# Second row sort rewritten as an odd-even merge network shared by VectorE and ScalarE

A Trainium2 kernel in raw Bass, reviewed for correctness before it was run.

## The reference

~~~python
import numpy as np
import jax
import jax.numpy as jnp
def _softmax(x, axis=-1):
    return jax.nn.softmax(x, axis=axis)
def _gelu(x):
    return jax.nn.gelu(x, approximate=True)
def _silu(x):
    return jax.nn.silu(x)
def _sigmoid(x):
    return jax.nn.sigmoid(x)
def _layernorm(x, axis=-1, eps=1e-05):
    m = jnp.mean(x, axis=axis, keepdims=True)
    v = jnp.var(x, axis=axis, keepdims=True)
    return (x - m) / jnp.sqrt(v + eps)
def _scatter_add(tgt, idx, src, axis=0):
    return tgt.at[idx].add(src)
def _segment_sum(src, seg, n):
    return jax.ops.segment_sum(src, seg, n)
kernel_name = 'mk_gnn_preln_d1_gnn_r8_a946c1'
def setup_inputs(seed: int=0):
    np.random.seed(seed)
    _w = jnp.asarray
    def _rec_inputs():
        import jax
        import jax.numpy as jnp
        _gk = jax.random.key(seed)
        x = -0.0002117 + 1 * jax.random.normal(jax.random.fold_in(_gk, 1), (12500, 256), jnp.float32)
        _s = jax.random.randint(jax.random.fold_in(_gk, 2), (100000,), 0, 12500, jnp.int32)
        _d = jax.random.randint(jax.random.fold_in(_gk, 3), (100000,), 0, 12500, jnp.int32)
        _loop = jnp.arange(12500, dtype=jnp.int32)
        src = jnp.concatenate([_s, _d, _loop])
        dst = jnp.concatenate([_d, _s, _loop])
        _o = jnp.argsort(dst, stable=True)
        src = src[_o]
        dst = dst[_o]
        return (x, src, dst)
    x, src, dst = _rec_inputs()
    def _L0_gnn_setup():
        import jax, jax.numpy as jnp
        import numpy as np
        N = 12500
        E = 200000
        D = 256
        BN_EPS = 1e-05
        def _batchnorm(x, gamma, beta):
            mu = jnp.mean(x, axis=0)
            var = jnp.var(x, axis=0)
            return (x - mu) * jax.lax.rsqrt(var + BN_EPS) * gamma + beta
        def _gin_conv(x, src, dst, n, W1, b1, gamma, beta, W2, b2):
            agg = jax.ops.segment_sum(x[src], dst, num_segments=n)
            h = x + agg
            h = jax.nn.relu(_batchnorm(h @ W1 + b1, gamma, beta))
            return jax.nn.relu(h @ W2 + b2)
        key = jax.random.key(seed)
        ks = jax.random.split(key, 8)
        x = jax.random.normal(ks[0], (N, D), dtype=jnp.float32)
        edge_index = jax.random.randint(ks[1], (2, E), 0, N, dtype=jnp.int64)
        s = 0.02
        inp = {'x': x, 'edge_index': edge_index, 'g0': jnp.ones((D,), jnp.float32), 'b0': jnp.zeros((D,), jnp.float32), 'W1a': jax.random.normal(ks[2], (D, D), jnp.float32) * s, 'b1a': jnp.zeros((D,), jnp.float32), 'g1': jnp.ones((D,), jnp.float32), 'bt1': jnp.zeros((D,), jnp.float32), 'W1b': jax.random.normal(ks[3], (D, D), jnp.float32) * s, 'b1b': jnp.zeros((D,), jnp.float32), 'W2a': jax.random.normal(ks[4], (D, D), jnp.float32) * s, 'b2a': jnp.zeros((D,), jnp.float32), 'g2': jnp.ones((D,), jnp.float32), 'bt2': jnp.zeros((D,), jnp.float32), 'W2b': jax.random.normal(ks[5], (D, D), jnp.float32) * s, 'b2b': jnp.zeros((D,), jnp.float32)}
        return inp
    _L0_gnn_all = _L0_gnn_setup()
    _L0_gnn_in = {k: v for k, v in _L0_gnn_all.items() if k in ('g0', 'b0', 'W1a', 'b1a', 'g1', 'bt1', 'W1b', 'b1b', 'W2a', 'b2a', 'g2', 'bt2', 'W2b', 'b2b')}
    del _L0_gnn_all
    return {'x': x, 'src': src, 'dst': dst, 'L0_gnn_g0': _L0_gnn_in['g0'], 'L0_gnn_b0': _L0_gnn_in['b0'], 'L0_gnn_W1a': _L0_gnn_in['W1a'], 'L0_gnn_b1a': _L0_gnn_in['b1a'], 'L0_gnn_g1': _L0_gnn_in['g1'], 'L0_gnn_bt1': _L0_gnn_in['bt1'], 'L0_gnn_W1b': _L0_gnn_in['W1b'], 'L0_gnn_b1b': _L0_gnn_in['b1b'], 'L0_gnn_W2a': _L0_gnn_in['W2a'], 'L0_gnn_b2a': _L0_gnn_in['b2a'], 'L0_gnn_g2': _L0_gnn_in['g2'], 'L0_gnn_bt2': _L0_gnn_in['bt2'], 'L0_gnn_W2b': _L0_gnn_in['W2b'], 'L0_gnn_b2b': _L0_gnn_in['b2b']}
def reference(x, src, dst, L0_gnn_g0, L0_gnn_b0, L0_gnn_W1a, L0_gnn_b1a, L0_gnn_g1, L0_gnn_bt1, L0_gnn_W1b, L0_gnn_b1b, L0_gnn_W2a, L0_gnn_b2a, L0_gnn_g2, L0_gnn_bt2, L0_gnn_W2b, L0_gnn_b2b):
    import jax
    import jax.numpy as jnp
    def _L0_gnn_ref(x, edge_index, g0, b0, W1a, b1a, g1, bt1, W1b, b1b, W2a, b2a, g2, bt2, W2b, b2b):
        import jax, jax.numpy as jnp
        import numpy as np
        N = 12500
        E = 200000
        D = 256
        BN_EPS = 1e-05
        def _batchnorm(x, gamma, beta):
            mu = jnp.mean(x, axis=0)
            var = jnp.var(x, axis=0)
            return (x - mu) * jax.lax.rsqrt(var + BN_EPS) * gamma + beta
        def _gin_conv(x, src, dst, n, W1, b1, gamma, beta, W2, b2):
            agg = jax.ops.segment_sum(x[src], dst, num_segments=n)
            h = x + agg
            h = jax.nn.relu(_batchnorm(h @ W1 + b1, gamma, beta))
            return jax.nn.relu(h @ W2 + b2)
        n = x.shape[0]
        src, dst = (edge_index[0], edge_index[1])
        h = _batchnorm(x, g0, b0)
        h = _gin_conv(h, src, dst, n, W1a, b1a, g1, bt1, W1b, b1b)
        h = jax.nn.relu(h)
        h = _gin_conv(h, src, dst, n, W2a, b2a, g2, bt2, W2b, b2b)
        return jax.nn.relu(h)
    edge_index = jnp.stack([src, dst])
    h = jnp.maximum(_layernorm(x, axis=-1), 0.0)
    x = x + _L0_gnn_ref(h, edge_index, L0_gnn_g0, L0_gnn_b0, L0_gnn_W1a, L0_gnn_b1a, L0_gnn_g1, L0_gnn_bt1, L0_gnn_W1b, L0_gnn_b1b, L0_gnn_W2a, L0_gnn_b2a, L0_gnn_g2, L0_gnn_bt2, L0_gnn_W2b, L0_gnn_b2b)
    return x
_drawn_inputs = setup_inputs
def setup_inputs(seed=0):
    import zlib
    import numpy as np
    out = dict(_drawn_inputs(seed))
    spreads = {'L0_gnn_g0': (1.0, 0.2),
     'L0_gnn_b0': (0.0, 0.636),
     'L0_gnn_b1a': (0.0, 2.0),
     'L0_gnn_g1': (1.0, 0.536),
     'L0_gnn_bt1': (0.0, 0.516),
     'L0_gnn_b1b': (0.0, 0.1),
     'L0_gnn_b2a': (0.0, 2.0),
     'L0_gnn_g2': (1.0, 0.2),
     'L0_gnn_bt2': (0.0, 0.532),
     'L0_gnn_b2b': (0.0, 0.1)}
    factors = {}
    for name, (base, spread) in spreads.items():
        noise = np.random.default_rng([zlib.crc32(name.encode()), seed]).standard_normal(out[name].shape)
        drawn = base * np.exp(spread * noise) if base else spread * noise
        out[name] = jnp.asarray(drawn.astype(out[name].dtype))
    for name, factor in factors.items():
        out[name] = (out[name] * factor).astype(out[name].dtype)
    return out
~~~

## The kernel before

This version passed the check below.

Parts that the change does not touch are left out, as marked.

~~~python
import math
from contextlib import ExitStack
from itertools import islice
import concourse.bass as bass
from concourse import mybir
P = 128
N = 12500
D = 256
E = 212500
KC = D // P
LN_EPS = 1e-5
BN_EPS = 1e-5
NB = (N + P - 1) // P
NPAD = NB * P
LAST = N - (NB - 1) * P
CH = 7
NCH = NB // CH
LB = NCH // 2
NPAIR = NB // 2
PB = 4
DP = 260
PITCH = NB + 2
NPOS = P * PITCH
STRIDES = (4, 5)
TABLE = (1 + len(STRIDES)) * NPOS + 8
LR = 1932
NR = (E + LR - 1) // LR
TAIL = E - (NR - 1) * LR
SORT = 2048
GIVEN = 16 * P
RAW = GIVEN // P
ROWS_OF = [4, 4, 3, 2, 2, 2, 1, 1, 1]
T = len(ROWS_OF)
NT = T * NR
PAIRED = {0: (2, 3), 1: (2, 3), 2: (1, 2), 4: (0, 1), 5: (0, 1), 3: (1,)}
CODED = list(PAIRED)
HOT_AT = {0: 0, 1: 2, 2: 4, 4: 6, 5: 8, 3: 10}
FIRST_AT = {0: 11, 1: 12, 2: 13, 3: 14, 6: 15, 7: 16, 8: 17}
UNITS = 18
PRODUCTS = [([(0, FIRST_AT[t])] if t in FIRST_AT else []) + [(d, HOT_AT[t] + i) for i, d in enumerate(PAIRED.get(t, ()))]
            for t in range(T)]
LAST_PAIRED = max(CODED) + 1
SINGLE = 7
PAIR = 5
SLOT_OVER = [(2 * P, -2.0 ** (32 * 6 - 127)), (3 * P, -2.0 ** (32 * 3 - 127)), (LAST_PAIRED * P, 2.0 ** (32 * 6 - 127))]
SLOT_UNDER = [(2 * P - 1, -2.0 ** (32 * 3 - 127)), (4 * P - 1, 0.0)]
UP = 512
PAD_SRC = 1000 * P + P - 1
SRC_CAP = 13500
REMOVED = float(2 ** 22)
DROPPED = float(2 ** 126)
WHOLE = 1.5 * 2 ** 23
LN_VAR_AT = (12, 47)
LN_REST_AT = (20, 50)
NODES_PER_ROW = LR * N / E
NODE_TOL = 60
LEAST = [g * NODES_PER_ROW - NODE_TOL for g in range(NR)]
BLOCK_END = [max(g for g in range(NR) if LEAST[g] < P * (b + 1)) for b in range(NB)]
BLOCKS_AFTER = [[b for b in range(NB) if BLOCK_END[b] == g] for g in range(NR)]
BLOCKS_REACHED = [min(NB, int(LEAST[g] + 2 * NODE_TOL) // P + 2) for g in range(NR)]
TWICE = 18
ONLY_PAIRS = range(LAST_PAIRED)
ONLY_SINGLES = range(LAST_PAIRED, T)
STORED_FIRST = 3
COPIES_BESIDE = 5
def tiles_of(layer, g):
    return ONLY_PAIRS if layer and g < TWICE else range(T)
TILES = ([(0, g, t) for g in range(NR) for t in range(T)]
         + [(1, g, t) for g in range(TWICE) for t in ONLY_SINGLES]
         + [(1, g, t) for g in range(NR) for t in tiles_of(1, g)])
NUMBER = {tile: k for k, tile in enumerate(TILES)}
# ... lines 72 to 75 left out
RING = 38
LANDINGS = 24
TILE_AT, TILE_BEFORE = [], []
# ... lines 79 to 89 left out
BN_EARLY = max(b for b in range(NB) if BLOCK_END[b - 1] + 4 <= NR - 4)
LAST_PIECES = [(0, 3), (3, 5), (5, 6), (6, 7)]
AT_ONCE = 4
TAKES = NR * RAW // AT_ONCE
QUARTER = 64
# ... lines 95 to 102 left out
ALU = mybir.AluOpType
ACT = mybir.ActivationFunctionType
def build(nc, x, src, dst, g0, b0, W1a, b1a, g1, bt1, W1b, b1b, W2a, b2a, g2, bt2, W2b, b2b, out):
    tables = [nc.dram_tensor(f"node_rows_{i}", (TABLE, DP), F32, kind="Internal").ap() for i in range(2)]
    layers = [(W1a, b1a, g1, bt1, W1b, b1b), (W2a, b2a, g2, bt2, W2b, b2b)]
    ctx = ExitStack()
    with ctx:
        def sb(name, shape, dt=F32):
            return ctx.enter_context(nc.sbuf_tensor(name, shape, dt))
        def pb(name, shape):
            return ctx.enter_context(nc.psum_tensor(name, shape, F32))
        def sem(name):
            return ctx.enter_context(nc.semaphore(name))
# ... lines 116 to 120 left out
        src_above = rows[:, 3 * GIVEN:3 * GIVEN + LR]
        temps = [rows[:, i * SORT:(i + 1) * SORT] for i in range(4)]
        temp_ints = [rows[:, :].bitcast(I32)[:, i * SORT:(i + 1) * SORT] for i in range(4)]
        gen_sums = rows[:, 0:NB * (QUARTER + 1)].rearrange("p (b f) -> p b f", f=QUARTER + 1)
        work = sb("work", [P, 3 * SORT])
        work_ints = work[:, :].bitcast(I32)
        keys, other, third = [work[:, i * SORT:(i + 1) * SORT] for i in range(3)]
        key_ints, other_ints, third_ints = [work_ints[:, i * SORT:(i + 1) * SORT] for i in range(3)]
        dst_int = third_ints[:, 0:GIVEN]
        src_int = other_ints[:, 0:GIVEN]
# ... lines 131 to 185 left out
        bn_shift = sb("bn_shift", [P, KC])
        bn_var = sb("bn_var", [P, KC])
        bn_root = sb("bn_root", [P, KC])
        bn_half = sb("bn_half", [P, KC])
        shift_row = sb("shift_row", [1, D])
        degree_row = sb("degree_row", [1, 2, P])
        agg_ps = [pb(f"agg_ps{i}", [P, 512]) for i in range(2)]
        tr_ps = [pb(f"tr_ps{i}", [P, 512]) for i in range(2)]
        lane_ps = pb("lane_ps", [P, 512])
        mm_ps = [pb(f"mm_ps{i}", [P, 512]) for i in range(2)]
        set_ps = pb("set_ps", [P, 512])
        pair_ps = tr_ps + mm_ps
        raw_ps = agg_ps + tr_ps + mm_ps + [set_ps, lane_ps]
        x_loaded = [sem(f"x_loaded{i}") for i in range(LB)]
        edges_loaded = sem("edges_loaded")
        consts_loaded = sem("consts_loaded")
        pool_consts = sem("pool_consts")
        pool_setup = sem("pool_setup")
        setup_done = sem("setup_done")
        setup_products = sem("setup_products")
        sort_step = sem("sort_step")
        checks_ready = sem("checks_ready")
        words_ready = sem("words_ready")
        lists_transposed = sem("lists_transposed")
        lists_ready = sem("lists_ready")
        raw_transposed = sem("raw_transposed")
        raw_taken = sem("raw_taken")
        walk_ready = sem("walk_ready")
        ln_summed = sem("ln_summed")
        ln_centred = sem("ln_centred")
        ln_squared = sem("ln_squared")
        bn_summed = sem("bn_summed")
        bn_centred = sem("bn_centred")
        newton_step = sem("newton_step")
        ln_measured = sem("ln_measured")
        ln_scaled = sem("ln_scaled")
        ln_rooted = sem("ln_rooted")
        bn_rooted = sem("bn_rooted")
        ln_ready = sem("ln_ready")
        h_ready = sem("h_ready")
        first_stored = sem("first_stored")
        table_stored = sem("table_stored")
        copies_stored = sem("copies_stored")
# ... lines 229 to 261 left out
        def block_of(b):
            return acc[:, bass.ds(b * DP, D)]
        def half_block(b, k):
            return acc[:, bass.ds(b * DP + k * P, P)]
        def chunk_of(c):
            return acc[:, c * (CH * DP):(c + 1) * (CH * DP)].rearrange("p (k f) -> p k f", f=DP)[:, :, 0:D]
        def dram_chunk(dram, c):
            return dram[c * (CH * P):(c + 1) * (CH * P), :].rearrange("(k p) f -> p k f", p=P)
        def short_chunk(dram, sbuf):
            first = (NCH - 1) * CH * P
            cut = first + (CH - 1) * P
            return ((dram[first:cut, :].rearrange("(k p) f -> p k f", p=P), sbuf[:, 0:CH - 1, :]),
                    (dram[cut:N, :], sbuf[0:LAST, CH - 1, :]))
        def x_slot(i):
            return rows[:, i * CH * D:(i + 1) * CH * D].rearrange("p (k f) -> p k f", f=D)
        def at(table, i):
            return table[0:1, bass.ds(i, 1)]
        def tile_rows(k, first, width):
            at_row = (TILE_AT[k] + first) * DP
            return rows[:, at_row:at_row + width]
        def landed(k):
            return 16 * (k // LANDINGS + 1)
        def last_landed(layer, i):
            return landed(max(k for k in range((layer + 1) * NT) if k % LANDINGS == i))
        def by_tile(of, tiles):
            return of[:, :].rearrange("p (g j) -> p j g", j=tiles)
        def bank_tiles(bank):
            return bank[:, :].rearrange("p (j g) -> p j g", g=P)[:, :, 0:NR]
        def places(table, b0, b1):
            return table[0:NPOS, :].rearrange("(p b) f -> p b f", b=PITCH)[:, b0:b1, :]
        def block_rows(b0, b1, step=1):
            return acc[:, :].rearrange("p (b f) -> p b f", f=DP)[:, b0:b1:step, :]
        def strided_places(table, b0, b1):
            for i, stride in enumerate(STRIDES):
                copy = table[(i + 1) * NPOS:(i + 2) * NPOS, :].rearrange("(r p j) f -> r p j f", r=stride, j=PITCH // stride)
                for r in range(stride):
                    first = b0 + (r - b0) % stride
                    n = len(range(first, b1, stride))
                    if n:
                        yield copy[r, :, first // stride:first // stride + n, :], block_rows(first, b1, stride)
        def spare_places(table):
            for b in range(NB, PITCH):
                yield places(table, b, b + 1), block_rows(NB, NB + 1)
                for i, stride in enumerate(STRIDES):
                    copy = table[(i + 1) * NPOS:(i + 2) * NPOS, :].rearrange("(r p j) f -> r p j f", r=stride, j=PITCH // stride)
                    yield copy[b % stride, :, b // stride:b // stride + 1, :], block_rows(NB, NB + 1)
            yield table[TABLE - 8:TABLE, :], acc[0:8, NB * DP:(NB + 1) * DP]
        EDGE_PIECES = ((0, 64), (64, NR - 1 - 64), (NR - 1, 1))
        EDGE_DMAS = 2 * len(EDGE_PIECES)
        CONST_DMAS = 6 + 8
        SPARE = sum(1 for _ in spare_places(tables[0]))
        COPY_DMAS = [sum(1 for _ in strided_places(tables[0], c * CH, (c + 1) * CH)) for c in range(NCH)]
        FIRST_DMAS = [16 * i * (STORED_FIRST + sum(COPY_DMAS[:STORED_FIRST])) for i in (1, 2)]
        TABLE_DMAS = [16 * (NCH - STORED_FIRST + 2 * SPARE), 16 * (2 * (NCH - STORED_FIRST) - 1 + len(LAST_PIECES) + 2 * SPARE)]
        COPIES_DMAS = [16 * i * sum(COPY_DMAS[STORED_FIRST:]) for i in (1, 2)]
        BN = 4
        POOL_LOADED = 5
        POOL_SETUP = 8
        SETUP_PLACES = 8
        SETUP_LANES = 23
        SRC_LIST = [(agg_ps[0], 0, 0, 4), (agg_ps[1], 0, 4, 8), (tr_ps[0], 0, 8, T)]
        LANE_LIST = [(tr_ps[0], 1, 8, T), (tr_ps[1], 0, 0, 4), (mm_ps[0], 0, 4, 8)]
        CODE_PLACES = [(set_ps, 0), (set_ps, 1), (set_ps, 2), (set_ps, 3), (mm_ps[1], 0), (mm_ps[1], 1)]
        def edge_rows(of, at, step, n, width):
            return bass.AP(of.tensor, of.offset + at, [[step, n], [1, width]])
        block = ctx.enter_context(nc.Block())
        @block.sync
        def _(sp):
            for c in range(2):
                sp.dma_start(chunk_of(c), dram_chunk(x, c)).then_inc(x_loaded[c], 16)
            sp.wait_ge(pool_consts, 1)
            for of, to, width in ((dst, dst_int, LR + 1), (src, src_int, LR)):
                for g, n in EDGE_PIECES:
                    width_of = width if g + n < NR else TAIL
                    sp.dma_start(to[g:g + n, 0:width_of], edge_rows(of, g * LR, LR, n, width_of)
                                 ).then_inc(edges_loaded, 16)
            for c in range(2, LB):
                sp.dma_start(chunk_of(c), dram_chunk(x, c)).then_inc(x_loaded[c], 16)
            for c in range(LB - 1):
                sp.wait_ge(x_loaded[c], 16)
                sp.dma_start(chunk_of(LB + c), dram_chunk(x, LB + c)).then_inc(x_loaded[c], 16)
            sp.wait_ge(x_loaded[LB - 1], 16)
            for dram, sbuf in short_chunk(x, chunk_of(NCH - 1)):
                sp.dma_start(sbuf, dram).then_inc(x_loaded[LB - 1], 16)
            sp.wait_ge(pool_consts, 2)
            for table in tables:
                for to, of in spare_places(table):
                    sp.dma_start(to, of).then_inc(table_stored, 16)
            def store_rows(t, c, done, count):
                sp.wait_ge(done, count)
                b0, b1 = c * CH, (c + 1) * CH
                sp.dma_start(places(tables[t], b0, b1), block_rows(b0, b1)
                             ).then_inc(first_stored if c < STORED_FIRST else table_stored, 16)
            def copies_of(t):
                for c in range(NCH):
                    for to, of in strided_places(tables[t], c * CH, (c + 1) * CH):
                        yield to, of, first_stored if c < STORED_FIRST else copies_stored
            def store_last_rows():
                for at_block, end in LAST_PIECES:
# ... lines 361 to 363 left out
            def store_last(dram, sbuf, stored, first):
                for at_block, end in LAST_PIECES:
                    sp.wait_ge(y_out, first + (NCH - 1) * CH + end)
                    rows_of = dram[((NCH - 1) * CH + at_block) * P:min(dram.shape[0], ((NCH - 1) * CH + end) * P), :]
                    if rows_of.shape[0] % P:
                        to, of = rows_of, sbuf[0:LAST, at_block, :]
# ... lines 370 to 408 left out
        def _(pool):
# ... lines 410 to 432 left out
            assert done == POOL_LOADED
            pool.wait_ge(pool_setup, done)
            setup(pool.tensor_tensor(node_steps, dst_rows[:, 0:LR], dst_rows[:, 1:LR + 1], ALU.subtract))
            setup(pool.tensor_tensor(src_above, src_rows[:, 0:LR], dst_rows[:, 0:LR], ALU.subtract))
            pool.wait_ge(pool_setup, done)
            setup(pool.tensor_tensor(keys[:, 0:LR], node_steps, node_steps, ALU.mult))
            assert done == POOL_SETUP
# ... lines 440 to 466 left out
        def _(pe):
# ... lines 468 to 510 left out
            def walk(layer):
# ... lines 512 to 581 left out
                with pe.If(pe.value_load(is_general[0:1, 0:1], min_val=0, max_val=1) == 1):
# ... lines 583 to 608 left out
                    pe.wait_ge(gen_summed, (layer + 1) * (D // QUARTER))
                    pe.sem_inc(tiles_done, 1)
                    for b in range(NB):
                        transpose_sum(b, b % 2)
# ... lines 613 to 627 left out
        def _(act):
            act.sem_inc(z_kept, 2)
            act.sem_inc(sum_taken, 2)
            def ln_sums(i, k):
                act.wait_ge(x_loaded[k], i * (32 if k == LB - 1 else 16) + 16)
                act.wait_ge(ln_squared, i * LB + max(k - 1, 0))
                first = (i * LB + k) * CH
                for b in range(first, first + CH):
# ... lines 636 to 648 left out
            def ln_root_of(i):
                half = slice(i * LB * CH, (i + 1) * LB * CH)
                act.wait_ge(ln_measured, i + 1)
                act.activation(ln_root[:, half], ln_var[:, half], ACT.Sqrt).then_inc(ln_rooted, 1)
            def normalize(i):
                act.wait_ge(ln_ready, i + 1)
# ... lines 655 to 676 left out
            for to, banks in ((src_raw, raw_ps[0:4]), (dst_raw, raw_ps[4:8])):
                for h in range(0, RAW, 4):
                    n = min(4, RAW - h)
                    ins = act.copy(by_tile(to, RAW)[:, h:h + n, :], bank_tiles(banks[h // 4])[:, 0:n, :])
            ins.then_inc(raw_taken, 1)
            ln_root_of(1)
            normalize(1)
            act.wait_ge(bn_summed, 1)
            for k, bank in enumerate((set_ps, agg_ps[1])):
                ins = act.activation(bn_less[:, k:k + 1], bank[:, 0:1], ACT.Copy, scale=-1.0 / N)
            ins.then_inc(bn_centred, 1)
            act.wait_ge(bn_centred, 1)
            for q in range(NPAIR):
                act.wait_ge(transposed, q + 1)
                if q == 0:
                    act.wait_ge(ln_squared, 2 * LB)
                if q >= 3:
                    act.wait_ge(pair_measured, q - 2)
                width = 2 * P if q < NPAIR - 1 else P + LAST
                for k in range(KC):
                    ins = act.activation(unread[2 * (q % 3) + k][:, 0:width], pair_ps[q % PB][:, k * 2 * P:k * 2 * P + width], ACT.Square,
                                         bias=bn_less[:, k:k + 1], accum_out=bn_square[:, k, q:q + 1])
                ins.then_inc(pair_measured, 1)
            act.wait_ge(lists_transposed, 1)
            for to, banks in ((src_all, SRC_LIST), (lane_all, LANE_LIST)):
                for bank, place, first, end in banks:
                    ins = act.copy(by_tile(to, T)[:, first:end, :], bank_tiles(bank)[:, place:place + end - first, :])
            ins.then_inc(lists_ready, 1)
            def add_self(layer):
                width = D + 1 if layer == 0 else D
                act.wait_ge(self_ready, 1)
                act.wait_ge(first_stored, FIRST_DMAS[layer])
                for b in range(NB):
                    if b == STORED_FIRST * CH:
                        act.wait_ge(table_stored, TABLE_DMAS[layer])
                        act.wait_ge(copies_stored, COPIES_DMAS[layer])
                    to = acc[:, b * DP:b * DP + width]
                    act.activation(to, to, ACT.Identity, scale=self_scale[:, 0:1]).then_inc(self_added, 1)
            def dense(layer):
                add_self(layer)
                if layer == 0:
                    bn_root_of(0)
                    act.wait_ge(consts_loaded, 16 * CONST_DMAS)
                bn_root_of(layer + 1)
                act.wait_ge(bn_step, (2 + layer) * BN)
# ... lines 722 to 730 left out
        def _(dve):
            dve.sem_inc(y_biased, 2)
            def inverse_root(stage, r, half, var, root, before, done):
                if stage == 0:
                    dve.reciprocal(r, root).then_inc(newton_step, 1)
                if stage == 1:
                    dve.wait_ge(newton_step, before + 1)
                    dve.scalar_tensor_tensor(half, var, -0.5, r, ALU.mult, ALU.mult).then_inc(newton_step, 1)
                if stage == 2:
                    dve.wait_ge(newton_step, before + 2)
                    dve.tensor_tensor(half, half, r, ALU.mult).then_inc(newton_step, 1)
                if stage == 3:
                    dve.wait_ge(newton_step, before + 3)
                    dve.scalar_tensor_tensor(r, half, 1.5, r, ALU.add, ALU.mult).then_inc(done, 1)
            def ln_half_of(i):
                return slice(i * LB * CH, (i + 1) * LB * CH)
            def ln_variances(i):
                dve.wait_ge(ln_squared, (i + 1) * LB)
                half = ln_half_of(i)
                dve.tensor_scalar(ln_var[:, half], ln_square[:, half], 1.0 / D, LN_EPS, ALU.mult, ALU.add).then_inc(ln_measured, 1)
            def ln_rest(i, stage):
                half = ln_half_of(i)
                if stage == 0:
                    dve.wait_ge(ln_rooted, i + 1)
                if stage < 4:
                    inverse_root(stage, ln_scale[:, half], ln_half[:, half], ln_var[:, half], ln_root[:, half], 3 * i, ln_scaled)
                if stage == 4:
                    dve.wait_ge(ln_scaled, i + 1)
                    dve.tensor_tensor(ln_bias[:, half], ln_less[:, half], ln_scale[:, half], ALU.mult).then_inc(ln_ready, 1)
            def ln_beside(n):
                for i in range(2):
                    if n == LN_VAR_AT[i]:
                        ln_variances(i)
                    if 0 <= n - LN_REST_AT[i] < 5:
                        ln_rest(i, n - LN_REST_AT[i])
            done = 0
            def setup(ins):
                nonlocal done
                ins.then_inc(setup_done, 1)
                done += 1
            first_dst = dst_rows[:, 0:1]
            dve.wait_ge(pool_setup, POOL_SETUP)
# ... lines 773 to 775 left out
            setup(dve.tensor_tensor(row_span[:, :], dst_rows[:, LR - 1:LR], first_dst, ALU.subtract))
            setup(dve.tensor_scalar(node_line[:, :], part_col[:, :], NODES_PER_ROW, float(N), ALU.mult, ALU.min))
            setup(dve.tensor_scalar(real_row[:, :], part_col[:, :], float(NR), None, ALU.is_lt))
            setup(dve.scalar_tensor_tensor(src_above, src_above, 0.0, node_steps, ALU.is_equal, ALU.mult))
            dve.wait_ge(setup_done, done)
            setup(dve.tensor_scalar(src_int, src_int, 7, None, ALU.logical_shift_right))
            dve.wait_ge(setup_done, done)
            setup(dve.scalar_tensor_tensor(src_rows, third_ints[:, 0:GIVEN], float(PITCH), src_int, ALU.mult, ALU.add))
            assert done == SETUP_PLACES
            setup(dve.tensor_scalar(row_base[:, :], first_block[:, :], float(P), None, ALU.mult))
            setup(dve.tensor_scalar(key_base[:, :], first_block[:, :], float(P), -float(UP * P), ALU.mult, ALU.add))
            setup(dve.tensor_scalar(fold_from[:, :], first_block[:, :], float(P), float(P), ALU.mult, ALU.add))
            setup(dve.tensor_tensor(node_off[:, 0:1], first_dst, node_line[:, :], ALU.subtract))
            setup(dve.tensor_scalar(checks[:, 1:2], row_span[:, :], P - 0.5, None, ALU.is_gt))
            setup(dve.scalar_tensor_tensor(checks[:, 2:3], first_dst, 0.0, ident[:, 0:1], ALU.is_gt, ALU.mult))
            dve.wait_ge(setup_done, done)
            setup(dve.scalar_tensor_tensor(other[:, 0:LR], src_above, 0.0, keys[:, 0:LR], ALU.add, ALU.add,
                                           accum_out=checks[:, 0:1]))
            setup(dve.tensor_tensor(node_off[:, 1:2], node_off[:, 0:1], node_off[:, 0:1], ALU.mult))
            setup(dve.tensor_tensor(first_lane[:, :], first_dst, row_base[:, :], ALU.subtract))
            setup(dve.tensor_scalar(third[:, 0:LR], dst_rows[:, 0:LR], key_base[:, 0:1], None, ALU.subtract))
            setup(dve.tensor_scalar(node_steps, dst_rows[:, 0:LR], fold_from[:, 0:1], float(P), ALU.is_ge, ALU.mult))
            setup(dve.memset(keys[:, LR:SORT], REMOVED))
            dve.wait_ge(setup_done, done)
            setup(dve.tensor_scalar(checks[:, 3:4], node_off[:, 1:2], float(NODE_TOL * NODE_TOL), None, ALU.is_gt))
            setup(dve.scalar_tensor_tensor(third[:, 0:LR], src_rows[:, 0:LR], float(P), third[:, 0:LR], ALU.mult, ALU.add))
            setup(dve.tensor_scalar(lanes_diag[:, :], ident[:, :], first_lane[:, 0:1], None, ALU.mult))
            assert done == SETUP_LANES
            sorted_to = 0
            def step(ins):
                nonlocal sorted_to
                ins.then_inc(sort_step, 1)
                sorted_to += 1
            def after():
                dve.wait_ge(sort_step, sorted_to)
            dve.wait_ge(setup_done, done)
            step(dve.tensor_tensor(third[:, 0:LR], third[:, 0:LR], node_steps, ALU.subtract))
            after()
            step(dve.scalar_tensor_tensor(keys[:, 0:LR], src_above, -REMOVED, third[:, 0:LR], ALU.mult, ALU.add))
            def sort_rows(beside=None):
                of, to = keys, other
                half, n = 1, 0
                while half < SORT:
                    by = half
                    while by:
                        ins, outs = [t.rearrange("p (n k) -> p n k", k=2 * by) for t in (of, to)]
                        low = ins[:, :, 0:by]
                        high = ins[:, :, 2 * by - 1:by - 1:-1] if by == half else ins[:, :, by:2 * by]
                        after()
                        step(dve.tensor_tensor(outs[:, :, 0:by], low, high, ALU.min))
                        step(dve.tensor_tensor(outs[:, :, by:2 * by], low, high, ALU.max))
                        of, to = to, of
                        by //= 2
                        n += 1
                        if beside:
                            beside(n)
                    half *= 2
                assert of is keys
            sort_rows(ln_beside)
            dve.wait_ge(setup_products, 1)
            dve.tensor_scalar(in_second[:, :], agg_ps[0][:, 0:NR], part_col[:, 0:1], None, ALU.is_gt)
            dve.tensor_scalar(in_first[:, :], agg_ps[0][:, 0:NR], part_col[:, 0:1], None, ALU.is_le)
            dve.tensor_scalar(group_col[:, :], agg_ps[0][0:1, P:P + NR], float(DP), None, ALU.mult)
            dve.wait_ge(raw_taken, 1)
            dve.tensor_copy(lane_ps[:, 0:3 * P], iota_row[:, :])
            a, b = temps[0], temps[1]
            a_ints = temp_ints[0]
            after()
            step(dve.tensor_scalar(third_ints, keys, float(SRC_CAP * P), None, ALU.min))
            after()
            step(dve.tensor_scalar(other_ints, third_ints, 7, None, ALU.logical_shift_right))
            step(dve.memset(keys[:, 0:1], 1000.0))
            after()
            step(dve.tensor_tensor(keys[:, 1:SORT], other_ints[:, 1:SORT], other_ints[:, 0:SORT - 1], ALU.subtract))
            after()
            second = temps[2]
            step(dve.tensor_scalar(a, keys, 5.0, None, ALU.is_le))
            step(dve.scalar_tensor_tensor(temps[3], keys, 4.0, keys, ALU.is_ge, ALU.mult))
            after()
            step(dve.scalar_tensor_tensor(b, keys, 8.0, a, ALU.is_equal, ALU.max))
            after()
            step(dve.scalar_tensor_tensor(a, keys, 10.0, b, ALU.is_equal, ALU.max))
            after()
            step(dve.tensor_tensor_scan(second, a, a, 0.0, ALU.is_gt, ALU.mult))
            step(dve.scalar_tensor_tensor(b, keys, 8.0, temps[3], ALU.is_ge, ALU.add))
            after()
            step(dve.scalar_tensor_tensor(a, keys, 10.0, b, ALU.is_ge, ALU.add))
            after()
            step(dve.scalar_tensor_tensor(b, keys, 3.0, a, ALU.mult, ALU.subtract))
            after()
            step(dve.tensor_tensor(b, b, temps[3], ALU.subtract))
            after()
            step(dve.memset(a[:, SORT - 1:SORT], 0.0))
            step(dve.scalar_tensor_tensor(a[:, 0:SORT - 1], b[:, 1:SORT], float(PAIR - SINGLE), second[:, 1:SORT],
                                          ALU.add, ALU.mult))
            after()
            step(dve.tensor_scalar(key_ints, a, float(SINGLE), None, ALU.add))
            step(dve.scalar_tensor_tensor(second, other_ints, float(SRC_CAP), second, ALU.is_ge, ALU.max))
            after()
            step(dve.tensor_scalar(key_ints, key_ints, 28, None, ALU.logical_shift_left))
            step(dve.tensor_scalar(a_ints, third_ints, P - 1, None, ALU.bitwise_and))
            step(dve.tensor_scalar(other_ints, other_ints, 14, None, ALU.logical_shift_left))
            after()
            step(dve.tensor_tensor(key_ints, key_ints, other_ints, ALU.bitwise_or))
            step(dve.tensor_scalar(third_ints, a_ints, 7, None, ALU.logical_shift_left))
            step(dve.tensor_scalar(second, second, -0.5, 2 * DROPPED, ALU.add, ALU.mult))
            after()
            step(dve.tensor_tensor(key_ints[:, 0:SORT - 1], key_ints[:, 0:SORT - 1], a_ints[:, 1:SORT], ALU.bitwise_or))
            after()
            step(dve.tensor_tensor(key_ints, key_ints, third_ints, ALU.bitwise_or))
            after()
            step(dve.tensor_tensor(keys, second, keys, ALU.max))
            sort_rows()
            after()
            for n, (slot, bound) in enumerate(SLOT_OVER):
                step(dve.tensor_scalar(slot_checks[:, n:n + 1], keys[:, slot:slot + 1], bound, None, ALU.is_le))
            for n, (slot, bound) in enumerate(SLOT_UNDER):
                n += len(SLOT_OVER)
                step(dve.tensor_scalar(slot_checks[:, n:n + 1], keys[:, slot:slot + 1], bound, None, ALU.is_ge))
            step(dve.tensor_scalar(slot_checks[:, 7:8], keys[:, T * P:T * P + 1], DROPPED, None, ALU.is_lt))
            slots, coded = slice(0, T * P), slice(0, LAST_PAIRED * P)
            place_ints, lane_ints, class_ints = third_ints[:, slots], other_ints[:, slots], temp_ints[3][:, coded]
            row_list, lane_list, code_list = temps[0][:, slots], temps[1][:, slots], temps[2][:, coded]
            apart = temps[3][:, LAST_PAIRED * P:2 * LAST_PAIRED * P]
            step(dve.tensor_scalar(place_ints, key_ints[:, slots], 14, 2 ** 14 - 1, ALU.logical_shift_right, ALU.bitwise_and))
            step(dve.tensor_scalar(lane_ints, key_ints[:, slots], 7, P - 1, ALU.logical_shift_right, ALU.bitwise_and))
            step(dve.tensor_scalar(lane_list, keys[:, slots], DROPPED, 256.0, ALU.is_ge, ALU.mult))
            step(dve.tensor_scalar(temp_ints[2][:, coded], key_ints[:, coded], P - 1, None, ALU.bitwise_and))
            step(dve.tensor_scalar(class_ints, key_ints[:, coded], 28, None, ALU.logical_shift_right))
            after()
            dve.tensor_scalar(checks[:, 4:12], slot_checks[:, :], real_row[:, 0:1], None, ALU.mult).then_inc(checks_ready, 1)
            step(dve.tensor_scalar(apart, class_ints, 8.0, None, ALU.is_ge))
            step(dve.tensor_tensor(lane_list, lane_list, lane_ints, ALU.add))
            after()
            step(dve.scalar_tensor_tensor(apart, class_ints, 11.0, apart, ALU.is_ge, ALU.add))
            fifths = keys[:, 0:LAST_PAIRED * P]
            step(dve.tensor_scalar(fifths, place_ints[:, coded], -float(UP + 2), 1.0 / 5, ALU.add, ALU.mult))
            rest_ints, quarter_ints = key_ints[:, SORT // 2:SORT // 2 + LAST_PAIRED * P], other_ints[:, coded]
            after()
            step(dve.scalar_tensor_tensor(apart, class_ints, 14.0, apart, ALU.is_ge, ALU.add))
# ... lines 916 to 918 left out
            after()
            single = other[:, SORT // 2:SORT // 2 + LAST_PAIRED * P]
            step(dve.tensor_scalar(single, class_ints, float(SINGLE), 8.0, ALU.is_equal, ALU.mult))
            step(dve.tensor_scalar(fifths, fifths, -WHOLE, None, ALU.add))
# ... lines 923 to 925 left out
            step(dve.tensor_tensor(apart, apart, single, ALU.add))
            fifth_row = keys[:, SORT // 2:SORT // 2 + LAST_PAIRED * P]
            step(dve.scalar_tensor_tensor(fifth_row, fifths, -5.0, place_ints[:, coded], ALU.mult, ALU.add))
            step(dve.tensor_tensor(fourth_row, fourth_row, place_ints[:, coded], ALU.subtract))
            after()
            step(dve.scalar_tensor_tensor(code_list, apart, float(P), temp_ints[2][:, coded], ALU.mult, ALU.add))
            copy_of = other[:, coded]
            step(dve.scalar_tensor_tensor(copy_of, apart, -3.0, class_ints, ALU.mult, ALU.add))
            step(dve.scalar_tensor_tensor(fifth_row, fifth_row, float(NPOS // 5), fifths, ALU.mult, ALU.add))
# ... lines 935 to 945 left out
            step(dve.tensor_scalar(temps[0][:, LAST_PAIRED * P:T * P], place_ints[:, LAST_PAIRED * P:T * P], -float(UP), NPOS - 1.0,
                                   ALU.add, ALU.min))
            after()
            dve.sem_inc(words_ready, 1)
            dve.wait_ge(setup_products, 2)
            setup(dve.tensor_scalar(check_sum[:, :], lane_ps[:, 3 * P:3 * P + 12], 0.0, 0.0, ALU.add, ALU.add,
                                    accum_out=faults[:, 0:1]))
            dve.wait_ge(setup_done, done)
            dve.tensor_scalar(is_general[:, :], faults[0:1, :], 0.5, None, ALU.is_gt)
            dve.tensor_scalar(self_scale[:, :], faults[:, :], 0.5, 1.0, ALU.is_lt, ALU.add).then_inc(self_ready, 1)
# ... lines 956 to 961 left out
            ins.then_inc(walk_ready, 1)
            def measure(half, b):
                for k in range(KC):
                    ins = dve.bn_stats(bn_stats[:, k, bass.ds(b * 6 + 3, 6)], half(k))
                return ins
            def place_of(b):
                return (b - BN_EARLY) % NB
            def scale_and_shift(which, gamma, beta):
                if which:
# ... lines 971 to 1171 left out
            def dense(layer):
                dve.wait_ge(z_measured, layer + 1)
                scale_and_shift(layer + 1, vec[:, 3 + 3 * layer, :], vec[:, 4 + 3 * layer, :])
                for b in range(NB):
# ... lines 1176 to 1182 left out
                    if layer == 0:
                        dve.tensor_scalar(block_of(b), pre_relu[:, par, :], 0.0, None, ALU.max).then_inc(y_out, 1)
                    else:
                        dve.scalar_tensor_tensor(block_of(b), pre_relu[:, par, :], 0.0, x_slot(c % 2)[:, u, :],
                                                 ALU.max, ALU.add).then_inc(y_out, 1)
            dve.wait_ge(walk_ready, 1)
            begin_walk(0)
# ... lines 1190 to 1195 left out
_INS = ["x", "src", "dst"] + [f"L0_gnn_{n}" for n in
                              ("g0", "b0", "W1a", "b1a", "g1", "bt1", "W1b", "b1b", "W2a", "b2a", "g2", "bt2", "W2b", "b2b")]
def kernel(**inputs):
# ... lines 1199 to 1203 left out
    for name in _INS:
        a = np.ascontiguousarray(inputs[name])
        arrays[f"in_{name}"] = a
        aps.append(nc.dram_tensor(f"in_{name}", a.shape, mybir.dt.from_np(a.dtype), kind="ExternalInput").ap())
    out = nc.dram_tensor("out_0", (N, D), F32, kind="ExternalOutput").ap()
# ... lines 1209 to 1212 left out
~~~

## The change

The second of the two 2048-wide row sorts becomes Batcher's odd-even merge sort instead of the bitonic network. In each merge step after the first of a run, VectorE compares only the middle of every piece. ScalarE copies the two ends that stay put into the other ping-pong buffer at the same time. `sort_step` tells ScalarE that the previous step has finished, and `sort_carried` tells VectorE that the ends have arrived, so the VectorE instructions become shorter.

~~~diff
--- before.py
+++ after.py
@@ -203,8 +203,10 @@
         pool_setup = sem("pool_setup")
         setup_done = sem("setup_done")
         setup_products = sem("setup_products")
         sort_step = sem("sort_step")
+        sort_base = sem("sort_base")
+        sort_carried = sem("sort_carried")
         checks_ready = sem("checks_ready")
         words_ready = sem("words_ready")
         lists_transposed = sem("lists_transposed")
         lists_ready = sem("lists_ready")
@@ -323,8 +325,24 @@
         LANE_LIST = [(tr_ps[0], 1, 8, T), (tr_ps[1], 0, 0, 4), (mm_ps[0], 0, 4, 8)]
         CODE_PLACES = [(set_ps, 0), (set_ps, 1), (set_ps, 2), (set_ps, 3), (mm_ps[1], 0), (mm_ps[1], 1)]
         def edge_rows(of, at, step, n, width):
             return bass.AP(of.tensor, of.offset + at, [[step, n], [1, width]])
+        def merge_steps():
+            half = 1
+            while half < SORT:
+                by = half
+                while by:
+                    yield half, by
+                    by //= 2
+                half *= 2
+        def compared(of, half, by):
+            pieces = of.rearrange("p (n w) -> p n w", w=2 * half)
+            if by == half:
+                return pieces[:, :, 0:by], pieces[:, :, by:2 * by]
+            both = pieces[:, :, by:2 * half - by].rearrange("p n (m c k) -> p n m c k", c=2, k=by)
+            return both[:, :, :, 0, :], both[:, :, :, 1, :]
+        SORT_BASE = 160
+        MERGES = sum(1 for half, by in merge_steps() if by < half)
         block = ctx.enter_context(nc.Block())
         @block.sync
         def _(sp):
             for c in range(2):
@@ -696,8 +714,17 @@
                 for k in range(KC):
                     ins = act.activation(unread[2 * (q % 3) + k][:, 0:width], pair_ps[q % PB][:, k * 2 * P:k * 2 * P + width], ACT.Square,
                                          bias=bn_less[:, k:k + 1], accum_out=bn_square[:, k, q:q + 1])
                 ins.then_inc(pair_measured, 1)
+            of, to, done = keys, other, SORT_BASE
+            for half, by in merge_steps():
+                if by < half:
+                    act.wait_ge(sort_step, done)
+                    act.wait_ge(sort_base, 1)
+                    ends = [t.rearrange("p (n w) -> p n w", w=2 * half) for t in (of, to)]
+                    act.copy(ends[1][:, :, 0:by], ends[0][:, :, 0:by])
+                    act.copy(ends[1][:, :, 2 * half - by:2 * half], ends[0][:, :, 2 * half - by:2 * half]).then_inc(sort_carried, 1)
+                of, to, done = to, of, done + 2
             act.wait_ge(lists_transposed, 1)
             for to, banks in ((src_all, SRC_LIST), (lane_all, LANE_LIST)):
                 for bank, place, first, end in banks:
                     ins = act.copy(by_tile(to, T)[:, first:end, :], bank_tiles(bank)[:, place:place + end - first, :])
@@ -805,8 +832,11 @@
             def step(ins):
                 nonlocal sorted_to
                 ins.then_inc(sort_step, 1)
                 sorted_to += 1
+            def step_count(n):
+                nonlocal sorted_to
+                sorted_to += n
             def after():
                 dve.wait_ge(sort_step, sorted_to)
             dve.wait_ge(setup_done, done)
             step(dve.tensor_tensor(third[:, 0:LR], third[:, 0:LR], node_steps, ALU.subtract))
@@ -830,8 +860,23 @@
                         if beside:
                             beside(n)
                     half *= 2
                 assert of is keys
+            def merge_sort_rows():
+                assert sorted_to == SORT_BASE, sorted_to
+                dve.sem_inc(sort_base, 1)
+                of, to, carried = keys, other, 0
+                for half, by in merge_steps():
+                    after()
+                    dve.wait_ge(sort_carried, carried)
+                    low, high = compared(of, half, by)
+                    low_to, high_to = compared(to, half, by)
+                    dve.tensor_tensor(low_to, low, high, ALU.min).then_inc(sort_step, 1)
+                    dve.tensor_tensor(high_to, low, high, ALU.max).then_inc(sort_step, 1)
+                    step_count(2)
+                    carried += by < half
+                    of, to = to, of
+                assert of is keys and carried == MERGES
             sort_rows(ln_beside)
             dve.wait_ge(setup_products, 1)
             dve.tensor_scalar(in_second[:, :], agg_ps[0][:, 0:NR], part_col[:, 0:1], None, ALU.is_gt)
             dve.tensor_scalar(in_first[:, :], agg_ps[0][:, 0:NR], part_col[:, 0:1], None, ALU.is_le)
@@ -884,10 +929,11 @@
             after()
             step(dve.tensor_tensor(key_ints, key_ints, third_ints, ALU.bitwise_or))
             after()
             step(dve.tensor_tensor(keys, second, keys, ALU.max))
-            sort_rows()
-            after()
+            merge_sort_rows()
+            after()
+            dve.wait_ge(sort_carried, MERGES)
             for n, (slot, bound) in enumerate(SLOT_OVER):
                 step(dve.tensor_scalar(slot_checks[:, n:n + 1], keys[:, slot:slot + 1], bound, None, ALU.is_le))
             for n, (slot, bound) in enumerate(SLOT_UNDER):
                 n += len(SLOT_OVER)
~~~

## The check

The check is the build for the chip, then a run in the instruction-level simulator with its race detector on. The run must end, and the outputs must be finite and agree with the reference within bounds. The ways it can end:

A. it passes
B. a data race: two accesses to the same memory (SBUF, PSUM or DRAM) that nothing orders, a PSUM bank conflict among them
C. a semaphore race: a wait that different increments can meet, or an increment or clear that is not ordered with a wait and can change what the wait sees
D. deadlock or hang: instructions wait on each other for ever, whether the build finds the cycle, the simulator stops, or the run times out
E. NaN or inf turns up in an output or on the way
F. wrong values: finite, but they differ from the reference by more than the check allows
G. a read of memory that was never written or still holds another tile's data, or an access out of bounds
H. the build refuses the kernel: no space, an operand or instruction that the hardware rules do not allow, or a check of the builder such as low-precision accumulation
I. the chip stops the program with an error

## The review, before the run

**Network and indices.** `merge_steps` yields 66 pairs for `SORT` = 2048. For `by < half`, `compared` takes `by:2*half-by` and splits it into `(m c k)`. The length 2·half − 2·by is a multiple of 2·by, so this is Batcher's comparator set. The carried ends `[0:by]` and `[2*half-by:2*half]` are exactly the rest. 66 swaps bring the result back to `keys`. Safe.

**Operand shapes.** `both[:, :, :, 0, :]` is a partition dimension plus n, m, k, so three free dimensions for `tensor_tensor`. The largest step is 2048 elements. Safe.

**Counts.** Two steps come before the first sort, which adds 132, giving 134. There are 26 `step` calls from the `third_ints` min to `tensor_tensor(keys, second, keys, ALU.max)`. The total is 160, so the `SORT_BASE` assertion holds. `MERGES` = 66 − 11 = 55, and ScalarE increments `sort_carried` 55 times. Safe.

**VectorE against ScalarE.**
- VectorE step i+1 waits for `sort_carried` to cover ScalarE's step i. Its reads of carried ends and its overwrite of `of` are therefore ordered.
- ScalarE step i waits for `sort_step` ≥ 160 + 2i, so VectorE step i−1 has finished reading `to` and writing `of`.
- The increment sits only on the second copy. Elsewhere the kernel likewise puts one increment on the last of several ScalarE instructions.
- After the sort, `dve.wait_ge(sort_carried, MERGES)` covers the final ends.

**ScalarE against itself.** This place deserves the least trust. Take half = 4.
- Step index 4 (by = 2) goes from `keys` to `other`: ScalarE writes `other` at `[0:2]` and `[6:8]` of each piece of eight.
- Step index 5 (by = 1) goes from `other` to `keys`: ScalarE reads `other` at `[0:1]` and `[7:8]`, the bytes its own previous copies wrote. It also writes `keys` at `[0:1]` and `[7:8]`, which those copies read.

Before index 5, ScalarE waits for `act.wait_ge(sort_step, done)` with done = 170. That proves VectorE finished index 4. VectorE's index 4 waited only for `sort_carried` ≥ 1, which is ScalarE's copy at index 2. ScalarE's index 4 runs beside VectorE's index 4, and its increment to 2 is first awaited by VectorE at index 5.

`sort_base` is raised once and says nothing about the copies. ScalarE never waits on `sort_carried`, so no chain orders its copies at index 4 before its reads at index 5. The same hole recurs in every run with two or more carried steps, from half = 4 to half = 1024.

Queue order alone is not enough. The Trainium skill's VectorE page records stale same-engine reads without a semaphore, including a ScalarE accumulator output used as the next instruction's scale. The kernel itself follows this rule:
- ScalarE waits on its own `bn_centred` before using `bn_less`.
- It waits on its own `pair_measured` before rewriting the `unread` scratch.
- VectorE calls `after()` between dependent steps.

In practice VectorE's step will often outlast the copies, so values would probably come out right. A detector working on ordering would still report the pair. A wait on `sort_carried` for the number of carries already issued, placed before the copies, would close it.

**Deadlock.** ScalarE reaches the loop after the pair squares, and VectorE now needs ScalarE during the second sort. This hangs only if TensorE's pair transposes wait on something VectorE produces after that sort, such as `checks_ready`. The TensorE code is not shown. ScalarE's order (pairs, then lists) suggests the pairs come first. Within the loop each side waits only for the other's earlier step.

**Numerics.** ScalarE copies bit-packed keys as fp32. The `UP` = 512 offset is evidently there to keep the exponent field above zero. `SRC_CAP` = 13500 keeps it at or below 250, so no key should be subnormal, infinite or NaN and the copies should be exact. Dropped keys are 2^126, which is also normal.

**Other.** Two more semaphores are allocated, which should fit. `wait_ge(sort_carried, 0)` is trivial, and a zero wait already exists on `ln_squared`.

Chances: A 13%, B 75%, C 3%, D 4%, E 0.5%, F 2%, G 0.5%, H 1.5%, I 0.5%.

Forecast: B.

## The result

The version failed with a data race.

~~~text
RaceCondition: Single-core race (core 0)
READ(work) without proper synchronization with prior op WRITE(work) which is Activation instruction #421, but this READ is only synchronized with Activation instructions through #420.
Prior Instruction I-21239 : ACT TensorCopy wait:S[sort_base]>=1 out=[dt.float32@work_set+2048:[[6144, 128], [8, 256], [1, 2]]] in=[dt.float32@work_set:[[6144, 128], [8, 256], [1, 2]]] 
Current Instruction I-21243 : ACT TensorCopy wait:S[sort_base]>=1 out=[dt.float32@work_set:[[6144, 128], [8, 256]]] in=[dt.float32@work_set+2048:[[6144, 128], [8, 256]]] 
~~~

## The repair

A later version passed the same check. Against the failing version:

~~~diff
--- before.py
+++ after.py
@@ -709,23 +709,25 @@
                 if q == 0:
                     act.wait_ge(ln_squared, 2 * LB)
                 if q >= 3:
                     act.wait_ge(pair_measured, q - 2)
                 width = 2 * P if q < NPAIR - 1 else P + LAST
                 for k in range(KC):
                     ins = act.activation(unread[2 * (q % 3) + k][:, 0:width], pair_ps[q % PB][:, k * 2 * P:k * 2 * P + width], ACT.Square,
                                          bias=bn_less[:, k:k + 1], accum_out=bn_square[:, k, q:q + 1])
                 ins.then_inc(pair_measured, 1)
-            of, to, done = keys, other, SORT_BASE
+            of, to, done, carried = keys, other, SORT_BASE, 0
             for half, by in merge_steps():
                 if by < half:
                     act.wait_ge(sort_step, done)
                     act.wait_ge(sort_base, 1)
+                    act.wait_ge(sort_carried, carried)
+                    carried += 1
                     ends = [t.rearrange("p (n w) -> p n w", w=2 * half) for t in (of, to)]
                     act.copy(ends[1][:, :, 0:by], ends[0][:, :, 0:by])
                     act.copy(ends[1][:, :, 2 * half - by:2 * half], ends[0][:, :, 2 * half - by:2 * half]).then_inc(sort_carried, 1)
                 of, to, done = to, of, done + 2
             act.wait_ge(lists_transposed, 1)
             for to, banks in ((src_all, SRC_LIST), (lane_all, LANE_LIST)):
                 for bank, place, first, end in banks:
                     ins = act.copy(by_tile(to, T)[:, first:end, :], bank_tiles(bank)[:, place:place + end - first, :])
             ins.then_inc(lists_ready, 1)
~~~

## Which parts matter

Each of these was run through the same check:

- only the part of the repair at lines 718 to 718 (from `of, to, done = keys, other, SORT_BASE`) of the failing version: failed with a data race, as before

## Why

The fault is in the ScalarE loop added by the change. A carried step reads bytes that ScalarE's own previous carried step wrote, and it waits only for VectorE.

Number the pairs of `merge_steps` from 0. They are (1,1) at 0, (2,2) at 1, (2,1) at 2, (4,4) at 3, (4,2) at 4 and (4,1) at 5. `of` and `to` start as `keys` and `other` and swap at every step, so even steps go from `keys` to `other`.

- At step 4 the first copy takes `[0:2]` of each piece of eight from `keys` to `other`. The prior instruction in the message has this shape: input `work_set`, output `work_set+2048`, both `[8, 256], [1, 2]`.
- At step 5 the first copy takes `[0:1]` back from `other` to `keys`. The current instruction has this shape: input `work_set+2048`, output `work_set`, both `[8, 256]`.

The second reads what the first wrote. It also overwrites `keys` bytes that the first read.

Before step 5 ScalarE runs `act.wait_ge(sort_step, done)` with done = 160 + 10 = 170. That proves VectorE finished step 4. VectorE had waited there for `sort_carried` ≥ 1, which is the increment of ScalarE's copies at step 2.

So what ScalarE learns about its own work reaches only to step 2. This fits the message: the read is synchronized "only" through Activation instruction #420, while the write is #421. `sort_base` is raised once, before the sort, and orders no copy after another.

The gap lies between consecutive carried steps of one run. The first carried step of a run is safe: VectorE's step just before it, with `by == half`, has waited for every earlier carry. The runs from half = 4 to half = 1024 have more than one carried step. That leaves 55 − 10 = 45 carried steps that could show the fault. The tool printed one pair.

The repair adds `act.wait_ge(sort_carried, carried)` before the copies and `carried += 1` after it. At step 5 `carried` is 2, so ScalarE waits for the increment on the second copy of step 4.

The increment is attached to the second copy only. The passing run shows the checker takes it to cover the first copy as well, which fits a ScalarE queue that is strict FIFO.

The wait cannot block for ever. It asks only for increments from copies already issued earlier in ScalarE's own program.

The wait supplies the missing order, so it cures the fault and does not merely silence the checker. It covers the read after write and the overwrite of bytes the previous copies read.

The changed first line only sets `carried` to 0. Applied alone it failed with a data race as before, so the wait and its counter make the difference. The two lines in the loop without that first line were not run; as Python they would use `carried` before it is assigned.

The evidence does not settle whether the simulator ever read stale values in the failing version, because the detector stopped it first.

## On a chip

Harm on a chip is possible but not shown: the Trainium skill's VectorE page reports stale same-engine reads without a semaphore, including a ScalarE accumulator output used as the next instruction's scale, but nothing shown measures plain ScalarE copies. In this code one other copy stands between each dependent pair, and ScalarE also waits for VectorE's step. The same page found that one intervening instruction cured the VectorE case, so stale keys look unlikely, though nothing guarantees their absence.

## The review in hindsight

The review was right and named the pair of steps that the tool printed. The deciding step was asking what "`act.wait_ge(sort_step, done)` with done = 170" proves about ScalarE's own copies. It followed the chain back through VectorE: "VectorE's index 4 waited only for `sort_carried` ≥ 1, which is ScalarE's copy at index 2." That fits the message, which stops at #420.

It treated the engine against itself as a separate question from VectorE against ScalarE, whose ordering was sound. It did not accept queue order as enough, and it backed this with the kernel's own waits on `bn_centred` and `pair_measured`. The wait it proposed is the one the repair adds.

## What to carry to other kernels

When ping-pong work is split between two engines, check each engine against itself as well as against its partner. A wait on the partner's semaphore proves only as much of one's own earlier work as the partner had waited for, which here was one carried step too few. Where ScalarE or VectorE reads back or overwrites what its own earlier instruction touched, and no partner's wait already covers that instruction, make it wait on its own completion semaphore with the count already issued, or drain it explicitly.
